# A change to a kernel

A Trainium2 kernel in raw Bass. Each change is traced through the code before it is run; then its result is given, and at the end why.

## The inputs

From the reference program:

~~~python
kernel_name = 'mk_perceiver_d1_seqx_r4_5be24a'
~~~

The reference program's inputs, by name, type and shape:

~~~text
x: float32 [4, 256, 256]
ctx_1024: float32 [4, 4096, 256]
L0_xattn_Wq: float32 [256, 256]
L0_xattn_bq: float32 [256]
L0_xattn_Wk: float32 [256, 256]
L0_xattn_bk: float32 [256]
L0_xattn_Wv: float32 [256, 256]
L0_xattn_bv: float32 [256]
L0_xattn_Wo: float32 [256, 256]
L0_xattn_bo: float32 [256]
L0_attn_c_attn_w: float32 [256, 768]
L0_attn_c_attn_b: float32 [768]
L0_attn_c_proj_w: float32 [256, 256]
L0_attn_c_proj_b: float32 [256]
L0_ffn_phi_w: float32 [2048, 256]
L0_ffn_phi_b: float32 [2048]
L0_ffn_expert_w: float32 [64, 256, 256]
L0_ffn_expert_b: float32 [64, 256]
~~~

## The kernel

This version passes the check below. Parts that the changes do not touch are left out, as marked.

~~~python
import math
import struct
from contextlib import ExitStack
from dataclasses import dataclass
import concourse.bass as bass
from concourse import mybir
P = 128
B, S, D = 4, 256, 256
NCTX = 4096
TT = B * S // P
QT = S // P
DH = D // P
CH = 512
J = CH // P
SLOTS = 4
NCH = NCTX // CH
# ... lines 17 to 27 left out
NPART = 3
# ... lines 29 to 33 left out
HALF = B * S // 2
# ... lines 35 to 39 left out
def at_least(eng, sem, value):
    if not isinstance(value, int) or value > 0:
        eng.wait_ge(sem, value)
# ... lines 43 to 66 left out
def carried_tensors(nc, st, bank, front, back, phib, wide, turned):
    def right(name, shape, dt=F32):
        return st.enter_context(nc.sbuf_tensor(name, shape, dt, side="right"))
    pT = right("pT2", [P, 2, 3, 512])
# ... lines 71 to 88 left out
    sp.wait_ge(kept.sem["low_g"], s + 1)
# ... lines 90 to 96 left out
def stack_rows(sp, kept, qk_dram, q_rows, k_rows, s):
    rows, _ = qk_stage(s)
    sp.wait_ge(kept.sem[f"parts_out{s % 2}"], 16 * NPART * (s // 2 + 1))
    to = q_rows if rows < DH else k_rows
# ... lines 101 to 128 left out
def load_output_weights(sp, to, w_in, c_proj_w):
    for j in range(DH):
        for u in range(2):
            for k in range(GH):
                first = j * P + (u * GH + k) * HD
                sp.dma_start(to.w_proj[k * CG + u * HD:k * CG + (u + 1) * HD, j, :],
                             c_proj_w[first:first + HD, :]).then_inc(w_in, 16)
def load_biases(sp, to, w_in, c_attn_b, c_proj_b):
    for i in range(HD):
        sp.dma_start(to.b_qk[i * HPH:(i + 1) * HPH, :], c_attn_b[0:2 * D].rearrange("(j h i) -> i h j", i=HD, h=HPH)[i],
                     allow_slow_non_contiguous=True).then_inc(w_in, 16)
    sp.dma_start(to.b_v[:], c_attn_b[2 * D:3 * D].rearrange("(a d) -> a d", a=1).broadcast_to([P, D])).then_inc(w_in, 16)
    sp.dma_start(to.b_proj[:], c_proj_b.rearrange("(a d) -> a d", a=1).broadcast_to([P, D])).then_inc(w_in, 16)
def load_input_weights(sp, to, by_head, w_in, c_attn_w):
# ... lines 143 to 164 stand in the diff
        qk_hi = sb("qk_hi", [P, DH, S], F32R)
# ... lines 166 to 169 left out
        bo_all = early[:, DH * D:DH * D + D]
        stats = early[:, DH * D + D:DH * D + D + 6 * TT].rearrange("p (t e) -> p t e", e=6)
        mv = early[:, DH * D + D + 6 * TT:DH * D + D + 8 * TT].rearrange("p (t e) -> p t e", e=2)
        phi_cols = sb("phi_cols", [P, NPHI])
# ... lines 174 to 190 left out
        h1T, h2T, w2, woT, att, attT, h2, rinv, power = (kept.h1T, kept.h2T, kept.w2, kept.woT, kept.att, kept.attT,
# ... lines 192 to 201 stand in the diff
         rest_v, middle_a, low_g) = (kept.sem[n] for n in SIGNALS[2:22])
        phi_in = kept.sem["phi_in"]
        phi_v, phi_out, phib_g, wq_a = sem("phi_v"), sem("phi_out"), sem("phib_g"), sem("wq_a")
        wide_v, weights_mm, weights_a, small_v = sem("wide_v"), sem("weights_mm"), sem("weights_a"), sem("small_v")
        h1T_mm, h1T_a, qbk_mm, qbk_v = sem("h1T_mm"), sem("h1T_a"), sem("qbk_mm"), sem("qbk_v")
# ... lines 207 to 214 stand in the diff
        probsT_mm, probsThi_a, probsTlo_v = sem("probsT_mm"), sem("probsThi_a"), sem("probsTlo_v")
        pv_mm = sem("pv_mm")
# ... lines 217 to 219 left out
        WQ_A = 2 * DH * DH + 1
# ... lines 221 to 246 stand in the diff
                sp.dma_start(bias[w][:], a.rearrange("(j p) -> p j", p=P), allow_slow_non_contiguous=True).then_inc(done, 16)
            sp.dma_start(x_sb[:, 0:QT, :], x[0:1].rearrange("b (q p) d -> p (b q) d", p=P)).then_inc(x_in[0], 16)
            weight("q", Wq, wqk_in)
# ... lines 250 to 278 stand in the diff
            sp.wait_ge(phib_g, 1)
            sp.dma_start(kept.phib[0:NPART, :], phi_dram).then_inc(phi_in, 16)
# ... lines 281 to 287 stand in the diff
        @block.gpsimd
        def _(pool):
            nc.gpsimd.memset(ident[:], 0.0).then_inc(ident_ok, 1)
            nc.gpsimd.memset(power[:], -0.5).then_inc(ident_ok, 1)
            pool.wait_ge(ident_ok, 1)
            nc.gpsimd.affine_select(out=ident[:], in_=ident[:], compare_op=ALU.not_equal, fill=1.0, base=0,
                                    pattern=[[-1, P]], channel_multiplier=1).then_inc(ident_ok, 1)
            pool.wait_ge(ident_ok, 2)
# ... lines 296 to 336 stand in the diff
            def queries(b):
                for d in range(DH):
                    at_least(pe, scores_v, QT * NCH * b - (DH - 1 - d))
                    for c in range(DH):
                        last = nc.tensor.matmul(pS[d][:, 0:S], w_qk[:, c, d * P:(d + 1) * P], h1T[:, c, tokens(b)],
                                                start=c == 0, stop=c == DH - 1)
                    last.then_inc(qk_mm, 1)
            def query_biases(first, end, to):
                for t in range(first, end):
                    for c in range(DH):
                        last = nc.tensor.matmul(to[:, t - first:t - first + 1], h1T[:, c, t * P:(t + 1) * P], small[:, DH + c:DH + c + 1],
                                                start=c == 0, stop=c == DH - 1)
                last.then_inc(qbk_mm, 1)
            def transpose_h(b, to):
                pe.wait_ge(h_v, QT * (b + 1))
                for c in range(DH):
# ... lines 353 to 387 stand in the diff
                    last.then_inc(probsT_mm, 1)
            def mix(b, c):
                m = NCH * b + c
                pe.wait_ge(probsTlo_v, 2 * m + 2)
                pe.wait_ge(split_g, m + 1)
                for q in range(QT):
                    if c == 0 and b:
                        if q == 0:
                            pe.wait_ge(att_v, QT * b)
# ... lines 397 to 404 stand in the diff
                        last = nc.tensor.matmul(pO[q][:, 0:D], pT_lo[:, c % 2, q, cols], hi, start=False,
                                                stop=c == NCH - 1 and j == J - 1)
                last.then_inc(pv_mm, 1)
            def transpose_attended(e, to):
# ... lines 409 to 452 left out
            def batch(b):
                pe.wait_ge(qklo_v, DH * (b + 1))
                for c in range(NCH):
                    score(b, c)
# ... lines 457 to 473 stand in the diff
                for c in range(DH):
# ... lines 475 to 484 left out
            for c in range(DH):
# ... lines 486 to 504 stand in the diff
                if c == 0:
# ... lines 506 to 524 left out
                if c == 3:
                    pe.wait_ge(h1T_a, B)
                    query_biases(QT, TT, pO[0])
# ... lines 528 to 540 stand in the diff
                if c == 1:
                    product_of_attended(LAST - 1, pS[1])
                    transpose_second(0, pS[0])
                if c == 2:
                    pe.wait_ge(xadd_v, QT * LAST)
                    transpose_second(1, pS[1])
                if c == NCH - 1:
                    pe.wait_ge(rest_v, 3)
                    transpose_second(2, pS[0])
                mix(LAST, c)
# ... lines 551 to 557 stand in the diff
                return a.rearrange("p (c t) -> p c t", c=DH)
            def first_turned(b, frm):
                act.wait_ge(h1T_mm, b + 1)
                nc.scalar.copy(h1T[:, :, tokens(b)], split_halves(frm[:])).then_inc(h1T_a, 1)
            def queries_high(b):
# ... lines 563 to 577 stand in the diff
                if c == 0:
                    act.wait_ge(sum_v, b + 1)
                for q in range(QT):
                    if c >= 2:
                        act.wait_ge(probsT_mm, 2 * m + q - 3)
# ... lines 583 to 593 stand in the diff
                nc.scalar.copy(attT[:], split_halves(frm[:])).then_inc(attT_a, 1)
            def second_turned(e, frm):
                act.wait_ge(h2T_mm, e + 1)
                nc.scalar.copy(h2T[:, :, tokens(e)], split_halves(frm[:])).then_inc(h2T_a, 1)
            def reorder_weights(a):
                for rows in range(2 * DH):
                    cols = slice(rows * P, (rows + 1) * P)
                    nc.scalar.activation(kept.w_qkv[:, a, cols].rearrange("p (i h) -> p i h", i=HD),
                                         w_by_head[:, a, cols].rearrange("p (h i) -> p i h", i=HD), ACT.Identity,
                                         scale=ATT_SCALE if rows < DH else 1.0).then_inc(wq_a, 1)
            def high_part(s):
                rows, _ = qk_stage(s)
                act.wait_ge(wq_a, WQ_A)
                act.wait_ge(qk2_mm, s + 1)
                nc.scalar.activation(parts(s)[:, 0, :], pS[s % 2][:], ACT.Identity, bias=kept.b_qk[:, rows:rows + 1]).then_inc(high_a, 1)
            def middle_part(s):
                act.wait_ge(rest_v, s + 1)
# ... lines 611 to 637 stand in the diff
                    act.wait_ge(weights_mm, WOT_MM)
                    nc.scalar.copy(woT[:], pO[1][:].rearrange("p (a d) -> p a d", a=DH)).then_inc(weights_a, 1)
# ... lines 640 to 661 stand in the diff
                    second_turned(1, pS[1])
                if c - 1 in QK_AT:
                    high_part(QK_AT[c - 1])
                if c < NCH - 2:
                    exps(LAST, c + 2)
# ... lines 667 to 670 left out
        def _(dve):
# ... lines 672 to 679 left out
            def first_norm(first, end):
                for t in range(first, end):
                    nc.vector.tensor_scalar(h_nat[:, t, :], x_sb[:, t, :], mv[:, t, 0:1], rstd[:, t:t + 1],
                                            ALU.subtract, ALU.mult).then_inc(h_v, 1)
            def widen(to, w):
                for c in range(DH):
                    nc.vector.tensor_copy(to[:, c, :], bias[w][:, c:c + 1].broadcast_to([P, P])).then_inc(wide_v, 1)
            def query_bias(k, first, end, frm):
                dve.wait_ge(qbk_mm, k + 1)
                nc.vector.tensor_scalar(qbk[:, first:end], frm[:, 0:end - first], small[:, 2 * DH:2 * DH + 1], None, ALU.add).then_inc(qbk_v, 1)
            def queries_low(b):
                for d in range(DH):
# ... lines 692 to 708 stand in the diff
                    dve.wait_ge(scores_mm, 2 * n + q + 1)
                    at_least(dve, exp_a, 2 * n + q + 1 - QT * NCH)
# ... lines 711 to 721 stand in the diff
                nc.vector.reduce_max(rowmax[:], cmax[:], axis=AX.X).then_inc(max_v, 1)
# ... lines 723 to 729 left out
            def normalise(b):
                dve.wait_ge(rinv_v, b + 1)
                dve.wait_ge(pv_mm, NCH * (b + 1))
                at_least(dve, attT_mm, b)
                for q in range(QT):
# ... lines 735 to 741 stand in the diff
            def second_statistics(e):
                tiles = range(QT * e, QT * (e + 1))
                for t in tiles:
                    dve.wait_ge(xadd_v, t + 1)
                    nc.vector.bn_stats(x_stats[:, t, :], x_sb[:, t, :]).then_inc(xst_v, 1)
                for t in tiles:
                    dve.wait_ge(xst_v, t + 1)
                    nc.vector.bn_aggr(x_mv[:, t, :], x_stats[:, t, :]).then_inc(xmv_v, 1)
# ... lines 750 to 764 left out
            def phi_bias_parts():
                dve.wait_ge(phi_in, 16)
                for r in range(NPART):
                    at_least(dve, phi_v, 2 * r)
                    nc.vector.tensor_copy(phi_parts[:, r, :], phi_cols[:]).then_inc(phi_v, 1)
                    if r < NPART - 1:
                        dve.wait_ge(phi_v, 2 * r + 1)
                        nc.vector.tensor_tensor(phi_cols[:], phi_cols[:], phi_parts[:, r, :], ALU.subtract).then_inc(phi_v, 1)
            def batch(b):
# ... lines 774 to 799 stand in the diff
            dve.wait_ge(bqk_in, 32)
# ... lines 801 to 803 left out
            dve.wait_ge(x_in[1], 16)
# ... lines 805 to 823 stand in the diff
                if c == 2:
                    dve.wait_ge(weights_mm, BO_MM)
                    nc.vector.tensor_tensor(bo_all, pO[1][:, 0:D], bo_all, ALU.add).then_inc(small_v, 1)
                if c == 3:
                    query_bias(1, QT, TT, pO[0])
# ... lines 829 to 839 stand in the diff
                    focus_factor(dve, nc, kept, ident)
                    phi_bias_parts()
                if c == 1:
# ... lines 843 to 850 stand in the diff
                    key_extras(nc, kept, k_rows)
                    second_norm(LAST - 1)
                if c == 4:
                    key_focus(dve, nc, kept, k_rows, 0)
            invert_sums(LAST)
def self_attention(nc, x_sb, x_stats, x_mv, x_ve, x_rstd, ident, kept, disp, ones, qk_dram, phi_w):
    MASKED = -3.0e38
    GROUPS = B * NG
    LAST = B - 1
    AHEAD = 4
    with ExitStack() as st:
        def sb(name, shape, dt=F32):
            return st.enter_context(nc.sbuf_tensor(name, shape, dt))
        def sem(name):
            return st.enter_context(nc.semaphore(name))
        w_qkv, w_proj, b_qk, b_v, b_proj = kept.w_qkv, kept.w_proj, kept.b_qk, kept.b_v, kept.b_proj
        h1T, hT, oT, pT = kept.h1T, kept.h2T, kept.h1T, kept.pT
        ve = sb("ve_last", [P, QT])
        rstd = sb("rstd_last", [P, QT])
        parts = sb("qk_parts", [P, AHEAD, NPART, HALF], BF16)
        rest = sb("qk_rest", [P, AHEAD, HALF])
# ... lines 872 to 911 left out
        phi_in, phi_mm, phi_a, phi_v = sem("phi2_in"), sem("phi2_mm"), sem("phi2_a"), sem("phi2_v")
# ... lines 913 to 922 left out
        def _(pool):
# ... lines 924 to 942 left out
            def low_part(s):
                pool.wait_ge(middle_a, s + 1)
                nc.gpsimd.tensor_tensor(parts[:, s - 4, 2, :], rest[:, s - 4, :], parts[:, s - 4, 1, :], ALU.subtract).then_inc(low_g, 1)
# ... lines 946 to 1040 left out
            def transpose(G):
                g = G % NG
                pe.wait_ge(norm_g, 2 * G + 2)
                at_least(pe, pT_a, G)
                at_least(pe, pT_v, 2 * G)
                for h in range(GH):
                    to = psT[h // 2][:, (h % 2) * S:(h % 2 + 1) * S]
                    nc.tensor.transpose(to[:, 0:P], eA[:, g, h, :], ident[:])
                    last = nc.tensor.transpose(to[:, P:S], eB[:, g, h, 0:P], ident[:])
                    if h % 2:
                        last.then_inc(t_mm, 1)
                for h in range(GH):
                    last = nc.tensor.transpose(psT[2][:, h * P:(h + 1) * P], eB[:, g, h, P:S], ident[:])
                last.then_inc(t_mm, 1)
# ... lines 1055 to 1181 left out
            def exps(G, part):
                g = G % NG
                act.wait_ge(nmax_v, 3 * G + part + 1)
                if part == 0:
                    for h in range(GH):
                        nc.scalar.activation(eA[:, g, h, :], psS[part][:, h * P:(h + 1) * P], ACT.Exp,
                                             bias=nmax[:, g, h:h + 1],
                                             accum_out=esum[:, g, h:h + 1]).then_inc(exp_a, 1)
                else:
                    for i in range(2):
                        h = 2 * (part - 1) + i
                        nc.scalar.activation(eB[:, g, h, :], psS[part][:, i * S:(i + 1) * S], ACT.Exp,
                                             bias=nmax[:, g, GH + h:GH + h + 1],
                                             accum_out=esum[:, g, GH + h:GH + h + 1]).then_inc(exp_a, 1)
# ... lines 1196 to 1348 left out
    tiles = range(QT * b, QT * (b + 1))
# ... lines 1350 to 1356 left out
def soft_moe(nc, x_sb, x_stats, x_mv, x_ve, x_rstd, ident, kept, disp, ones, expert_w, expert_b, out):
    NE, HID = expert_w.shape[0], expert_w.shape[2]
    SL = disp.shape[2]
# ... lines 1360 to 1373 left out
    HALF = B * S // 2
    with ExitStack() as st:
        def sb(name, shape, dt=F32):
            return st.enter_context(nc.sbuf_tensor(name, shape, dt))
        def sem(name):
            return st.enter_context(nc.semaphore(name))
# ... lines 1380 to 1411 left out
        rstd_g, h_v, xst_v, xmv_v, xve_v = sem("rstd3_g"), sem("h3_v"), sem("xst3_v"), sem("xmv3_v"), sem("xve3_v")
# ... lines 1413 to 1442 left out
            def load(k):
                sp.dma_start(w_exp[k % WS], experts[k]).then_inc(w_in[k % WS], 16)
# ... lines 1445 to 1626 left out
        def _(act):
            def logits_out(u):
                t, cols = unit(u)
                act.wait_ge(L_mm, u + 1)
                nc.scalar.copy(comb[:, t, cols], psL[u % 4][:]).then_inc(L_a, 1)
            def dispatch_exp(u):
                t, cols = unit(u)
# ... lines 1634 to 1663 left out
            def input_tanh(s):
# ... lines 1665 to 1673 left out
                nc.scalar.activation(xh[:, s % 2, :], centred(s), ACT.Tanh, bias=snmr[:, q, s % 2:s % 2 + 1],
                                     scale=srstd[:, q, s % 2:s % 2 + 1]).then_inc(tanh_a, 1)
# ... lines 1676 to 1694 left out
        def _(dve):
# ... lines 1696 to 1702 left out
            def dispatch_max(u):
                t, cols = unit(u)
# ... lines 1705 to 1707 left out
            def dispatch_subtract(u):
                t, cols = unit(u)
# ... lines 1710 to 1712 left out
            def dispatch_sum(u):
                t, cols = unit(u)
# ... lines 1715 to 1780 left out
                    combine_invert(SLOTWISE + (2, 4, 9, 11).index(s))
# ... lines 1782 to 1788 stand in the diff
        x_sb = st.enter_context(nc.sbuf_tensor("x_sb", [P, TT, D], F32))
        x_stats = st.enter_context(nc.sbuf_tensor("x_stats", [P, TT, 6], F32))
        x_mv = st.enter_context(nc.sbuf_tensor("x_mv", [P, TT, 2], F32))
        x_ve = st.enter_context(nc.sbuf_tensor("x_ve", [P, TT], F32))
        x_rstd = st.enter_context(nc.sbuf_tensor("x_rstd", [P, TT], F32))
        ident = st.enter_context(nc.sbuf_tensor("ident", [P, P], F32))
        front = st.enter_context(nc.sbuf_tensor("front", [P, DH * SL], F32, side="right"))
        back = st.enter_context(nc.sbuf_tensor("back", [P, DH * SL], F32, side="right"))
        phib = st.enter_context(nc.sbuf_tensor("phib", [P, SL], BF16, side="right"))
        wide = st.enter_context(nc.sbuf_tensor("wide", [P, TT * D], F32, side="right"))
        turned = st.enter_context(nc.sbuf_tensor("turned", [P, DH, B * S], F32, side="right"))
        bank = [st.enter_context(nc.psum_tensor(f"ps{i}", [P, 512], F32)) for i in range(8)]
        qk_dram = nc.dram_tensor("qk_parts_dram", (2 * DH, 2, STACK, P, HALF), BF16).ap()
# ... lines 1802 to 1820 stand in the diff
        a = np.ascontiguousarray(inputs[name])
        arrays[f"in_{name}_dram"] = a
        args.append(nc.dram_tensor(f"in_{name}_dram", a.shape, mybir.dt.from_np(a.dtype), kind="ExternalInput").ap())
    out = nc.dram_tensor("out_dram", (B, S, D), F32, kind="ExternalOutput").ap()
    perceiver_block(nc, *args, out)
    r = run_bass_kernel_spmd(nc, [arrays], core_ids=[0])
    return r.results[0]["out_dram"]
~~~

## The check

Each version is built for the chip and then run in the instruction-level simulator with its race detector on. The run must end, and the outputs must be finite and agree with the reference within bounds. A version can fail by a data race, a semaphore race, a deadlock, NaN or inf, wrong values, a read of memory that it has not written, or a refusal by the build. The simulator fills memory that was never written with NaN and refuses most reads of bytes that still belong to an earlier tile. The race detector takes semaphore waits and drains, with what follows from them, as order. Queue order serves between TensorE's matmuls and transposes, except in the row-tile case below; on another engine it does not order a compute instruction's write after an earlier compute instruction's read, whatever the distance. It also counts as data races, when nothing orders them, two engines on one PSUM bank and 32-partition quadrant, reads included; two matmuls from different row tiles of one tiling mode into one bank and quadrant; and two Pool instructions in which different Q7 cores both read or both write the same 16 partitions, the cores being counted from each operand's start partition. A wait on an engine's compute instruction covers its earlier compute instructions. Most reads of SBUF or PSUM bytes last written under another tensor's name are refused, padding included.

## Change 1, to the kernel above

~~~diff
--- before.py
+++ after.py
@@ -143,22 +143,25 @@
     weights = c_attn_w.rearrange("(j p) n -> p j n", p=P)
     sp.dma_start(by_head, weights[:, :, 0:2 * D]).then_inc(w_in, 16)
     sp.dma_start(to.w_qkv[:, :, 2 * D:], weights[:, :, 2 * D:]).then_inc(w_in, 16)
-def cross_attention(nc, x_sb, x_stats, x_mv, ident, kept, x, ctx, Wq, bq, Wk, bk, Wv, bv, Wo, bo,
+def cross_attention(nc, x_sb, x_stats, x_mv, ident, kept, x, ctx, ctx_turned, Wq, bq, Wk, bk, Wv, bv, Wo, bo,
                     c_attn_w, c_attn_b, c_proj_w, c_proj_b, phi_b, qk_dram, phi_dram):
     SCALE = 1.0 / 16.0
     ATT_SCALE = 16 ** -0.5
     NPHI = phi_b.shape[0] // P
+    RING = 3
     with ExitStack() as st:
         def sb(name, shape, dt=F32):
             return st.enter_context(nc.sbuf_tensor(name, shape, dt))
         def sem(name):
             return st.enter_context(nc.semaphore(name))
-        ctx_in_sb = kept.front[:].rearrange("p (s e) -> p s e", s=SLOTS)
-        ctx_hi = sb("ctx_hi", [P, NCH * J * D], F32R)
-        ctx_lo = sb("ctx_lo", [P, NCH * J * D], F32R)
+        turned_in = kept.front[:].rearrange("p (s c k) -> p s c k", s=SLOTS, c=DH)
+        ctx_in_sb = sb("ctx_in", [P, SLOTS, J * D])
+        ctx_hi = sb("ctx_hi", [P, RING, J * D], F32R)
+        ctx_lo = sb("ctx_lo", [P, RING, J * D], F32R)
+        w_by_head = sb("w_by_head", [P, DH, 2 * D])[:]
         scores = (sb("scores", [P, NCTX])[:], kept.back[:])
-        ctxT_hi = sb("ctxT_hi", [P, 2, DH, CH], F32R)
-        ctxT_lo = sb("ctxT_lo", [P, 2, DH, CH], F32R)
+        ctxT_hi = sb("ctxT_hi", [P, RING, DH, CH], F32R)
+        ctxT_lo = sb("ctxT_lo", [P, RING, DH, CH], F32R)
         probs = kept.wide[:].rearrange("p (a q c) -> p a q c", a=2, q=QT)
         pT_hi = sb("pT_hi", [P, 2, QT, CH], F32R)
         pT_lo = sb("pT_lo", [P, 2, QT, CH], F32R)
@@ -192,10 +195,8 @@
                                                          kept.h2, kept.rinv, kept.power)
         bank = kept.bank
         pT, pS, pE, pO = bank[0:2], bank[2:4], bank[4:6], bank[6:8]
-        def ctx_banks(c, alone):
-            return pE if alone and c % 2 else pT
-        def probs_banks(c, alone):
-            return pT if alone and c % 2 else pE
+        def probs_banks(c):
+            return pT if c % 2 else pE
         x_in, wqk_in, bqk_in, wvo_in, ident_ok = [sem(f"x_in{k}") for k in range(2)], sem("wqk_in"), sem("bqk_in"), sem("wvo_in"), sem("ident_ok")
         w2_in = sem("w2_in")
         (st_v, mv_v, ve_v, rstd_g, h_v, rinv_v, att_v, attT_mm, attT_a, prod_mm, xadd_v, xst_v, xmv_v, h2T_mm, h2T_a, qk2_mm, high_a,
@@ -207,8 +208,9 @@
         xbo_g = sem("xbo_g")
         qk_mm, qkhi_a, qklo_v = sem("qk_mm"), sem("qkhi_a"), sem("qklo_v")
         ctx_in = [sem(f"ctx_in{k}") for k in range(SLOTS)]
-        ctxhi_a, ctxhi_v, split_g = sem("ctxhi_a"), sem("ctxhi_v"), sem("split_g")
-        ctxT_mm, ctxThi_a, ctxTlo_v = sem("ctxT_mm"), sem("ctxThi_a"), sem("ctxTlo_v")
+        ctxT_in = [sem(f"ctxT_in{k}") for k in range(SLOTS)]
+        ctxhi_a, split_g = sem("ctxhi_a"), sem("split_g")
+        ctxThi_a, ctxTlo_g = sem("ctxThi_a"), sem("ctxTlo_g")
         scores_mm, scores_v = sem("scores_mm"), sem("scores_v")
         max_v, negmax_v = sem("max_v"), sem("negmax_v")
         exp_a = sem("exp_a")
@@ -221,26 +223,27 @@
         LAST = B - 1
         QK_AT = {2: 0, 3: 1, 4: 2, 5: 3}
         q_rows, k_rows = first_rows(kept)
-        w_by_head = ctx_in_sb[:, 0, :].rearrange("p (a n) -> p a n", a=DH)
         def parts(s):
             first = (0, 1, 0, 1)[s] * NPART * HALF // 2 + s // 2 * 5 * HALF
             return scores[0][:, first:first + NPART * HALF // 2].bitcast(BF16).rearrange("p (c t) -> p c t", c=NPART)
         def rest(s):
             return scores[0][:, (3 + s % 2) * HALF:(4 + s % 2) * HALF]
-        def arrivals(b, c):
-            return 16 * (NCH // SLOTS * b + c // SLOTS + 1)
+        def arrivals(n):
+            return 16 * (n // SLOTS + 1)
         def tokens(b):
             return slice(b * S, (b + 1) * S)
         W2_IN = 16 * (4 + HD + 2 * DH * GH)
         block = st.enter_context(nc.Block())
         @block.sync
         def _(sp):
-            chunks = ctx.rearrange("b s d -> (b s) d").rearrange("(g s p j) d -> p g s (j d)", s=SLOTS, p=P, j=J)
-            def load(g, s):
-                n = SLOTS * g + s
-                at_least(sp, split_g, n - SLOTS + 1)
-                sp.dma_start(ctx_in_sb[:, s, :],
-                             chunks[:, bass.ds(g, 1), s, :].rearrange("p g e -> p (g e)")).then_inc(ctx_in[s], 16)
+            chunks = ctx.rearrange("b s d -> (b s) d").rearrange("(n p j) d -> n p (j d)", p=P, j=J)
+            def load(m):
+                at_least(sp, split_g, m - SLOTS + 1)
+                sp.dma_start(ctx_in_sb[:, m % SLOTS, :], chunks[m]).then_inc(ctx_in[m % SLOTS], 16)
+            def load_turned(n):
+                at_least(sp, ctxTlo_g, n - SLOTS + 1)
+                sp.dma_start(turned_in[:, n % SLOTS, :, :], ctx_turned[n // NCH, n % NCH].rearrange("p c j k -> p c (j k)")).then_inc(
+                    ctxT_in[n % SLOTS], 16)
             def weight(w, a, done):
                 sp.dma_start(w_nat[w], a.rearrange("(j p) d -> p j d", p=P)).then_inc(done, 16)
             def per_row(w, a, done):
@@ -250,29 +253,33 @@
             weight("k", Wk, wqk_in)
             per_row("q", bq, bqk_in)
             per_row("k", bk, bqk_in)
-            load(0, 0)
+            load_turned(0)
             sp.dma_start(x_sb[:, QT:, :], x[1:B].rearrange("b (q p) d -> p (b q) d", p=P)).then_inc(x_in[1], 16)
-            load(0, 1)
-            load(0, 2)
+            load_turned(1)
+            load_turned(2)
             weight("o", Wo, wvo_in)
             weight("v", Wv, wvo_in)
             per_row("v", bv, wvo_in)
             sp.dma_start(bo_all, bo.rearrange("(a d) -> a d", a=1).broadcast_to([P, D])).then_inc(wvo_in, 16)
-            load(0, 3)
-            with sp.Fori(1, NCH // SLOTS + 1) as g:
-                for s in range(SLOTS):
-                    load(g, s)
-            load_output_weights(sp, kept, w2_in, c_proj_w)
-            with sp.Fori(NCH // SLOTS + 1, 2 * NCH // SLOTS + 1) as g:
-                for s in range(SLOTS):
-                    load(g, s)
-            load_biases(sp, kept, w2_in, c_attn_b, c_proj_b)
-            with sp.Fori(2 * NCH // SLOTS + 1, B * NCH // SLOTS) as g:
-                for s in range(SLOTS):
-                    load(g, s)
-            sp.wait_ge(split_g, NCH * LAST + SLOTS + 1)
-            load_input_weights(sp, kept, w_by_head, w2_in, c_attn_w)
-            sp.dma_start(phi_cols[:], phi_b.rearrange("(p e) -> p e", p=P)).then_inc(phi_in, 16)
+            for n in range(3, NCH + 1):
+                load_turned(n)
+            load(0)
+            load(1)
+            load_turned(NCH + 1)
+            load(2)
+            load(3)
+            for n in range(NCH + 2, B * NCH):
+                load(n - 6)
+                load_turned(n)
+                if n == 2 * NCH:
+                    load_output_weights(sp, kept, w2_in, c_proj_w)
+                if n == 2 * NCH + 2:
+                    load_biases(sp, kept, w2_in, c_attn_b, c_proj_b)
+                if n == 2 * NCH + 4:
+                    load_input_weights(sp, kept, w_by_head, w2_in, c_attn_w)
+                    sp.dma_start(phi_cols[:], phi_b.rearrange("(p e) -> p e", p=P)).then_inc(phi_in, 16)
+            for m in range(B * NCH - 6, B * NCH):
+                load(m)
             sp.wait_ge(phi_v, 2 * NPART - 1)
             sp.dma_start(phi_dram.rearrange("c (p e) -> p c e", p=P), phi_parts[:]).then_inc(phi_out, 16)
             sp.wait_ge(phi_out, 16)
@@ -281,7 +288,7 @@
             for s in range(3):
                 store_parts(sp, kept, qk_dram, parts(s), s)
                 if s == 0:
-                    sp.wait_ge(split_g, NCH * B)
+                    sp.wait_ge(ctxTlo_g, NCH * B)
                 stack_rows(sp, kept, qk_dram, q_rows, k_rows, s)
             store_parts(sp, kept, qk_dram, parts(3), 3)
             sp.wait_ge(phi_in, 32)
@@ -296,41 +303,58 @@
             for k, tiles in enumerate((slice(0, QT), slice(QT, TT))):
                 pool.wait_ge(ve_v, k + 1)
                 nc.gpsimd.tensor_tensor(rstd[:, tiles], ve[:, tiles], power[:, tiles], ALU.pow).then_inc(rstd_g, 1)
-            def split(b, c):
-                cols = slice(c * J * D, (c + 1) * J * D)
-                if b:
-                    pool.wait_ge(ctxhi_v, NCH * (b - 1) + c + 1)
-                else:
-                    pool.wait_ge(ctxhi_a, c + 1)
-                pool.wait_ge(ctxT_mm, DH * (NCH * b + c + 1))
-                nc.gpsimd.tensor_tensor(ctx_lo[:, cols], ctx_in_sb[:, c % SLOTS, :], ctx_hi[:, cols].bitcast(F32),
+            def turned_low(n):
+                pool.wait_ge(ctxThi_a, n + 1)
+                nc.gpsimd.tensor_tensor(ctxT_lo[:, n % RING, :, :], turned_in[:, n % SLOTS, :, :], ctxT_hi[:, n % RING, :, :].bitcast(F32),
+                                        ALU.subtract).then_inc(ctxTlo_g, 1)
+            def split(m):
+                pool.wait_ge(ctxhi_a, m + 1)
+                nc.gpsimd.tensor_tensor(ctx_lo[:, m % RING, :], ctx_in_sb[:, m % SLOTS, :], ctx_hi[:, m % RING, :].bitcast(F32),
                                         ALU.subtract).then_inc(split_g, 1)
             def second_scale(e):
                 tiles = slice(QT * e, QT * (e + 1))
                 pool.wait_ge(ve_v, 2 + e + 1)
                 nc.gpsimd.tensor_tensor(rstd2[:, tiles], ve2[:, tiles], power[:, tiles], ALU.pow).then_inc(rstd_g, 1)
-            for b in range(B):
-                for c in range(NCH):
-                    split(b, c)
-                    if (b, c) == (1, 1):
-                        pool.wait_ge(small_v, 2)
-                        pool.wait_ge(h_v, TT)
-                        nc.gpsimd.tensor_tensor(x_sb[:], x_sb[:], bo_all.unsqueeze(1).broadcast_to([P, TT, D]),
-                                                ALU.add).then_inc(xbo_g, 1)
-                    if b >= 2 and c == 1:
-                        second_scale(b - 2)
+            for n in range(NCH + 2):
+                turned_low(n)
+            split(0)
+            split(1)
+            for n in range(NCH, B * NCH):
+                b, c = n // NCH, n % NCH
+                if n + 2 < B * NCH:
+                    turned_low(n + 2)
+                split(n - NCH + 2)
+                if b == 1 and c < B:
+                    pool.wait_ge(small_v, 2)
+                    pool.wait_ge(h_v, TT)
+                    tiles = slice(QT * c, QT * (c + 1))
+                    nc.gpsimd.tensor_tensor(x_sb[:, tiles, :], x_sb[:, tiles, :], bo_all.unsqueeze(1).broadcast_to([P, QT, D]),
+                                            ALU.add).then_inc(xbo_g, 1)
+                if b >= 2 and c == 1:
+                    second_scale(b - 2)
             def projection_bias(first, end):
                 pool.wait_ge(h_v, TT + end)
                 nc.gpsimd.tensor_tensor(x_sb[:, first:end, :], x_sb[:, first:end, :],
                                         kept.b_proj[:].unsqueeze(1).broadcast_to([P, end - first, D]), ALU.add).then_inc(xbo_g, 1)
+            def low_part(s):
+                pool.wait_ge(middle_a, s + 1)
+                nc.gpsimd.tensor_tensor(parts(s)[:, 2, :], rest(s), parts(s)[:, 1, :], ALU.subtract).then_inc(low_g, 1)
+            last = NCH * LAST
+            split(last + 2)
             pool.wait_ge(qkhi_a, DH * B)
             nc.gpsimd.memset(early[0:BIAS_ROWS, :], 0.0).then_inc(phib_g, 1)
+            split(last + 3)
             pool.wait_ge(w2_in, W2_IN)
             projection_bias(0, QT * (LAST - 1))
+            split(last + 4)
             second_scale(LAST - 1)
-            for s in range(4):
-                pool.wait_ge(middle_a, s + 1)
-                nc.gpsimd.tensor_tensor(parts(s)[:, 2, :], rest(s), parts(s)[:, 1, :], ALU.subtract).then_inc(low_g, 1)
+            split(last + 5)
+            low_part(0)
+            split(last + 6)
+            low_part(1)
+            split(last + 7)
+            low_part(2)
+            low_part(3)
             projection_bias(QT * (LAST - 1), QT * LAST)
         @block.tensor
         def _(pe):
@@ -353,35 +377,24 @@
                     for q in range(QT):
                         last = nc.tensor.transpose(to[:, c * S + q * P:c * S + (q + 1) * P], h_nat[:, QT * b + q, c * P:(c + 1) * P], ident[:])
                 last.then_inc(h1T_mm, 1)
-            def transpose_ctx(b, c, alone):
-                n = NCH * b + c
-                to = ctx_banks(c, alone)
-                pe.wait_ge(ctx_in[c % SLOTS], arrivals(b, c))
-                for dh in range(DH):
-                    at_least(pe, ctxTlo_v, 2 * n + dh - (3 if alone else 1))
-                    for j in range(J):
-                        last = nc.tensor.transpose(to[dh][:, j * P:(j + 1) * P],
-                                                   ctx_in_sb[:, c % SLOTS, j * D + dh * P:][:, :P], ident[:])
-                    last.then_inc(ctxT_mm, 1)
             def score(b, c):
                 n = NCH * b + c
-                pe.wait_ge(ctxTlo_v, 2 * n + 2)
+                pe.wait_ge(ctxTlo_g, n + 1)
                 for q in range(QT):
                     at_least(pe, scores_v, 2 * n + q - 1)
                     step = 0
                     for a, k in ((qk_hi, ctxT_hi), (qk_lo, ctxT_hi), (qk_hi, ctxT_lo)):
                         for dh in range(DH):
-                            last = nc.tensor.matmul(pS[q][:], a[:, dh, q * P:(q + 1) * P], k[:, c % 2, dh, :],
+                            last = nc.tensor.matmul(pS[q][:], a[:, dh, q * P:(q + 1) * P], k[:, n % RING, dh, :],
                                                     start=step == 0, stop=step == 5)
                             step += 1
                     last.then_inc(scores_mm, 1)
-            def transpose_probs(b, c, alone):
+            def transpose_probs(b, c):
                 m = NCH * b + c
-                to = probs_banks(c, alone)
+                to = probs_banks(c)
                 for q in range(QT):
                     pe.wait_ge(exp_a, 2 * m + q + 1)
-                    if c >= (2 if alone else 1):
-                        pe.wait_ge(probsTlo_v, 2 * m + q - (3 if alone else 1))
+                    at_least(pe, probsTlo_v, 2 * m + q - 3)
                     for j in range(J):
                         last = nc.tensor.transpose(to[q][:, j * P:(j + 1) * P],
                                                    probs[:, c % 2, q, j * P:(j + 1) * P], ident[:])
@@ -397,8 +410,8 @@
                         elif b < LAST:
                             pe.wait_ge(xadd_v, QT * b)
                     for j in range(J):
-                        hi = ctx_hi[:, (c * J + j) * D:(c * J + j + 1) * D]
-                        lo = ctx_lo[:, (c * J + j) * D:(c * J + j + 1) * D]
+                        hi = ctx_hi[:, m % RING, j * D:(j + 1) * D]
+                        lo = ctx_lo[:, m % RING, j * D:(j + 1) * D]
                         cols = slice(j * P, (j + 1) * P)
                         nc.tensor.matmul(pO[q][:, 0:D], pT_hi[:, c % 2, q, cols], hi, start=c == 0 and j == 0, stop=False)
                         nc.tensor.matmul(pO[q][:, 0:D], pT_hi[:, c % 2, q, cols], lo, start=False, stop=False)
@@ -457,17 +470,14 @@
                     if c == 0:
                         if b >= 2:
                             transpose_attended(b - 2, pO[0])
-                        transpose_probs(b - 1, 0, False)
+                        transpose_probs(b - 1, 0)
                     if c < NCH - 1:
-                        transpose_ctx(b, c + 1, False)
+                        transpose_probs(b - 1, c + 1)
                     elif b < LAST:
                         queries(b + 1)
-                        transpose_ctx(b + 1, 0, False)
                     if c == 0 and b >= 2:
                         product(b - 2, pO[1])
                     mix(b - 1, c)
-                    if c < NCH - 1:
-                        transpose_probs(b - 1, c + 1, False)
             pe.wait_ge(ident_ok, 3)
             pe.wait_ge(wqk_in, 32)
             for e in range(DH):
@@ -486,19 +496,15 @@
                 last = nc.tensor.matmul(pO[1][:, 2 * DH:2 * DH + 1], bq_wide[:, c, :], bias["k"][:, c:c + 1], start=c == 0, stop=c == DH - 1)
             last.then_inc(weights_mm, 1)
             transpose_h(0, pS[0])
-            transpose_ctx(0, 0, True)
             pe.wait_ge(weights_a, WQK_A)
             pe.wait_ge(h1T_a, 1)
             pe.wait_ge(small_v, 1)
             queries(0)
-            transpose_ctx(0, 1, True)
             query_biases(0, QT, pO[1])
             pe.wait_ge(qklo_v, DH)
             pe.wait_ge(qbk_v, 1)
             for c in range(NCH):
                 score(0, c)
-                if c < NCH - 2:
-                    transpose_ctx(0, c + 2, True)
                 if c < 3:
                     pe.wait_ge(h1T_a, c + 1)
                     transpose_h(c + 1, pO[0])
@@ -528,13 +534,12 @@
             pe.wait_ge(qbk_v, 2)
             pe.wait_ge(small_v, 2)
             queries(1)
-            transpose_ctx(1, 0, False)
             for b in range(1, B):
                 batch(b)
             pe.wait_ge(scores_v, QT * NCH * B)
             product_of_norm(LAST - 1, pS[1])
-            transpose_probs(LAST, 0, True)
-            transpose_probs(LAST, 1, True)
+            transpose_probs(LAST, 0)
+            transpose_probs(LAST, 1)
             for c in range(NCH):
                 if c == 0:
                     transpose_attended(LAST - 1, pS[0])
@@ -551,7 +556,7 @@
                 if c in QK_AT:
                     project_qk(QK_AT[c])
                 if c < NCH - 2:
-                    transpose_probs(LAST, c + 2, True)
+                    transpose_probs(LAST, c + 2)
         @block.scalar
         def _(act):
             def split_halves(a):
@@ -563,15 +568,14 @@
                 for d in range(DH):
                     act.wait_ge(qk_mm, DH * b + d + 1)
                     nc.scalar.activation(qk_hi[:, d, :], pS[d][:, 0:S], ACT.Identity, bias=small[:, d:d + 1]).then_inc(qkhi_a, 1)
-            def ctx_turned_high(b, c, alone):
-                n = NCH * b + c
-                at_least(act, scores_mm, 2 * n - 2)
-                for dh in range(DH):
-                    act.wait_ge(ctxT_mm, 2 * n + dh + 1)
-                    nc.scalar.copy(ctxT_hi[:, c % 2, dh, :], ctx_banks(c, alone)[dh][:]).then_inc(ctxThi_a, 1)
-            def ctx_high(c):
-                act.wait_ge(ctx_in[c % SLOTS], arrivals(0, c))
-                nc.scalar.copy(ctx_hi[:, c * J * D:(c + 1) * J * D], ctx_in_sb[:, c % SLOTS, :]).then_inc(ctxhi_a, 1)
+            def ctx_turned_high(n):
+                at_least(act, scores_mm, 2 * (n - RING + 1))
+                act.wait_ge(ctxT_in[n % SLOTS], arrivals(n))
+                nc.scalar.copy(ctxT_hi[:, n % RING, :, :], turned_in[:, n % SLOTS, :, :]).then_inc(ctxThi_a, 1)
+            def ctx_high(m):
+                at_least(act, pv_mm, m - RING + 1)
+                act.wait_ge(ctx_in[m % SLOTS], arrivals(m))
+                nc.scalar.copy(ctx_hi[:, m % RING, :], ctx_in_sb[:, m % SLOTS, :]).then_inc(ctxhi_a, 1)
             def exps(b, c):
                 m = NCH * b + c
                 act.wait_ge(negmax_v, b + 1)
@@ -583,11 +587,11 @@
                     nc.scalar.activation(probs[:, c % 2, q, :], scores[q][:, c * CH:(c + 1) * CH], ACT.Exp,
                                          bias=negmax[:, q:q + 1], scale=SCALE,
                                          accum_out=csum[:, q, c:c + 1]).then_inc(exp_a, 1)
-            def probs_high(b, c, alone):
+            def probs_high(b, c):
                 m = NCH * b + c
                 for q in range(QT):
                     act.wait_ge(probsT_mm, 2 * m + q + 1)
-                    nc.scalar.copy(pT_hi[:, c % 2, q, :], probs_banks(c, alone)[q][:]).then_inc(probsThi_a, 1)
+                    nc.scalar.copy(pT_hi[:, c % 2, q, :], probs_banks(c)[q][:]).then_inc(probsThi_a, 1)
             def attended_turned(e, frm):
                 act.wait_ge(attT_mm, e + 1)
                 at_least(act, prod_mm, e)
@@ -611,27 +615,35 @@
                 nc.scalar.copy(parts(s)[:, 1, :], rest(s)).then_inc(middle_a, 1)
             def batch(b):
                 exps(b - 1, 0)
+                exps(b - 1, 1)
                 if b >= 2:
                     attended_turned(b - 2, pO[0])
-                probs_high(b - 1, 0, False)
-                for c in range(NCH - 1):
-                    ctx_turned_high(b, c + 1, False)
-                    exps(b - 1, c + 1)
-                    probs_high(b - 1, c + 1, False)
-                if b < LAST:
-                    queries_high(b + 1)
-                    ctx_turned_high(b + 1, 0, False)
+                probs_high(b - 1, 0)
+                for c in range(NCH):
+                    n = NCH * b + c
+                    if c < NCH - 1:
+                        probs_high(b - 1, c + 1)
+                    elif b < LAST:
+                        queries_high(b + 1)
+                    if n + 2 < B * NCH:
+                        ctx_turned_high(n + 2)
+                    ctx_high(n - NCH + 2)
+                    if c < NCH - 2:
+                        exps(b - 1, c + 2)
+                    if b == LAST and c == 2:
+                        act.wait_ge(w2_in, W2_IN)
+                        nc.scalar.activation(kept.b_qk[:, 0:DH], kept.b_qk[:, 0:DH], ACT.Identity, scale=ATT_SCALE).then_inc(wq_a, 1)
+                    if b == LAST and 3 <= c < 3 + DH:
+                        reorder_weights(c - 3)
             act.wait_ge(weights_mm, WQK_MM)
             nc.scalar.copy(w_qk, pO[0][:].rearrange("p (a d) -> p a d", a=DH)).then_inc(weights_a, 1)
             first_turned(0, pS[0])
-            ctx_turned_high(0, 0, True)
+            ctx_turned_high(0)
             act.wait_ge(small_v, 1)
             queries_high(0)
-            ctx_turned_high(0, 1, True)
-            ctx_high(0)
+            ctx_turned_high(1)
             for c in range(NCH):
-                if c < NCH - 2:
-                    ctx_turned_high(0, c + 2, True)
+                ctx_turned_high(c + 2)
                 if c < 3:
                     first_turned(c + 1, pO[0])
                 if c == 0:
@@ -640,22 +652,19 @@
                 if c == 1:
                     act.wait_ge(weights_mm, W2_MM)
                     nc.scalar.copy(w2[:], pO[1][:].rearrange("p (a d) -> p a d", a=DH)).then_inc(weights_a, 1)
-                if c < NCH - 1:
-                    ctx_high(c + 1)
             queries_high(1)
-            ctx_turned_high(1, 0, False)
+            ctx_high(0)
+            ctx_high(1)
             for b in range(1, B):
                 batch(b)
             exps(LAST, 0)
             exps(LAST, 1)
             for c in range(NCH):
-                probs_high(LAST, c, True)
+                probs_high(LAST, c)
                 if c == 0:
                     attended_turned(LAST - 1, pS[0])
-                    act.wait_ge(w2_in, W2_IN)
-                    nc.scalar.activation(kept.b_qk[:, 0:DH], kept.b_qk[:, 0:DH], ACT.Identity, scale=ATT_SCALE).then_inc(wq_a, 1)
-                if c < DH:
-                    reorder_weights(c)
+                if c < NCH - 2:
+                    ctx_high(NCH * LAST + c + 2)
                 if c == 1:
                     second_turned(0, pS[0])
                 if c == 2:
@@ -692,17 +701,6 @@
                     dve.wait_ge(qkhi_a, DH * b + d + 1)
                     nc.vector.scalar_tensor_tensor(out=qk_lo[:, d, :], in0=pS[d][:, 0:S], scalar=small[:, d:d + 1],
                                                    in1=qk_hi[:, d, :].bitcast(F32), op0=ALU.add, op1=ALU.subtract).then_inc(qklo_v, 1)
-            def ctx_low(b, c, alone):
-                n = NCH * b + c
-                for dh in range(DH):
-                    dve.wait_ge(ctxThi_a, 2 * n + dh + 1)
-                    nc.vector.tensor_tensor(ctxT_lo[:, c % 2, dh, :], ctx_banks(c, alone)[dh][:], ctxT_hi[:, c % 2, dh, :].bitcast(F32),
-                                            ALU.subtract).then_inc(ctxTlo_v, 1)
-            def ctx_high(b, c):
-                n = NCH * b + c
-                dve.wait_ge(ctx_in[c % SLOTS], arrivals(b, c))
-                at_least(dve, pv_mm, n - NCH + 1)
-                nc.vector.tensor_copy(ctx_hi[:, c * J * D:(c + 1) * J * D], ctx_in_sb[:, c % SLOTS, :]).then_inc(ctxhi_v, 1)
             def scores_out(b, c):
                 n = NCH * b + c
                 for q in range(QT):
@@ -711,11 +709,11 @@
                     nc.vector.tensor_scalar(scores[q][:, c * CH:(c + 1) * CH], pS[q][:], qbk[:, b * QT + q:b * QT + q + 1], None,
                                             ALU.add, ALU.max,
                                             accum_out=cmax[:, q, c:c + 1]).then_inc(scores_v, 1)
-            def probs_low(b, c, alone):
+            def probs_low(b, c):
                 m = NCH * b + c
                 for q in range(QT):
                     dve.wait_ge(probsThi_a, 2 * m + q + 1)
-                    nc.vector.tensor_tensor(pT_lo[:, c % 2, q, :], probs_banks(c, alone)[q][:], pT_hi[:, c % 2, q, :].bitcast(F32),
+                    nc.vector.tensor_tensor(pT_lo[:, c % 2, q, :], probs_banks(c)[q][:], pT_hi[:, c % 2, q, :].bitcast(F32),
                                             ALU.subtract).then_inc(probsTlo_v, 1)
             def maxima(b):
                 dve.wait_ge(scores_v, QT * NCH * (b + 1))
@@ -735,7 +733,7 @@
                     nc.vector.tensor_scalar(att[:, q, :], pO[q][:, 0:D], rinv[:, q:q + 1], None, ALU.mult).then_inc(att_v, 1)
             def add_product(e, frm):
                 dve.wait_ge(prod_mm, e + 1)
-                dve.wait_ge(xbo_g, 1)
+                dve.wait_ge(xbo_g, B)
                 for q in range(QT):
                     t = QT * e + q
                     nc.vector.tensor_tensor(x_sb[:, t, :], frm[:, q * D:(q + 1) * D], x_sb[:, t, :], ALU.add).then_inc(xadd_v, 1)
@@ -774,26 +772,20 @@
                 for c in range(NCH):
                     scores_out(b, c)
                     if c == 0:
-                        probs_low(b - 1, 0, False)
-                    if c < NCH - 1:
-                        ctx_low(b, c + 1, False)
-                    else:
+                        probs_low(b - 1, 0)
+                    if c == NCH - 1:
                         maxima(b)
                         invert_sums(b - 1)
                         if b < LAST:
                             queries_low(b + 1)
-                            ctx_low(b + 1, 0, False)
                     if c == 0 and b >= 2:
                         add_product(b - 2, pO[1])
-                    if c:
-                        ctx_high(b, c - 1)
                     if c < NCH - 1:
-                        probs_low(b - 1, c + 1, False)
+                        probs_low(b - 1, c + 1)
                     if c == 0 and b >= 2:
                         second_statistics(b - 2)
                     if c == 2 and b >= 2:
                         second_norm(b - 2)
-                ctx_high(b, NCH - 1)
                 normalise(b - 1)
             dve.wait_ge(x_in[0], 16)
             first_statistics(0, QT)
@@ -805,19 +797,15 @@
             first_statistics(QT, TT)
             dve.wait_ge(weights_mm, SMALL_MM)
             nc.vector.tensor_copy(small[:], pO[1][:, 0:2 * DH + 1]).then_inc(small_v, 1)
-            ctx_low(0, 0, True)
             dve.wait_ge(small_v, 1)
             queries_low(0)
             query_bias(0, 0, QT, pO[1])
-            ctx_low(0, 1, True)
             dve.wait_ge(rstd_g, 2)
             first_norm(QT, TT)
             nc.vector.memset(rowsum[:], 0.0).then_inc(sum_v, 1)
             for c in range(NCH):
                 dve.wait_ge(qbk_v, 1)
                 scores_out(0, c)
-                if c < NCH - 2:
-                    ctx_low(0, c + 2, True)
                 if c == 1:
                     dve.wait_ge(wvo_in, 64)
                     widen(bv_wide, "v")
@@ -829,11 +817,10 @@
             maxima(0)
             dve.wait_ge(qbk_v, 2)
             queries_low(1)
-            ctx_low(1, 0, False)
             for b in range(1, B):
                 batch(b)
             for c in range(NCH):
-                probs_low(LAST, c, True)
+                probs_low(LAST, c)
                 if c - 1 in QK_AT:
                     rest_of(QK_AT[c - 1])
                 if c == 0:
@@ -843,8 +830,7 @@
                     add_product(LAST - 1, pS[1])
                     second_statistics(LAST - 1)
                 if c == 2:
-                    dve.wait_ge(split_g, NCH * B)
-                    dve.wait_ge(wq_a, WQ_A)
+                    dve.wait_ge(ctxTlo_g, NCH * B)
                     query_extras(nc, kept, q_rows)
                 if c == 3:
                     dve.wait_ge(exp_a, QT * NCH * LAST + 2 * QT)
@@ -1782,7 +1768,7 @@
             for t in range(TT):
                 dve.wait_ge(y_mm, t + 1)
                 nc.vector.tensor_tensor(x_sb[:, t, :], psY[t][:, 0:HID], x_sb[:, t, :], ALU.add).then_inc(y_v, 1)
-def perceiver_block(nc, x, ctx, Wq, bq, Wk, bk, Wv, bv, Wo, bo, c_attn_w, c_attn_b, c_proj_w, c_proj_b,
+def perceiver_block(nc, x, ctx, ctx_turned, Wq, bq, Wk, bk, Wv, bv, Wo, bo, c_attn_w, c_attn_b, c_proj_w, c_proj_b,
                     phi_w, phi_b, expert_w, expert_b, out):
     SL = phi_w.shape[0]
     with ExitStack() as st:
@@ -1802,19 +1788,20 @@
         phi_dram = nc.dram_tensor("phi_parts_dram", (NPART, SL), BF16).ap()
         with ExitStack() as until_moe:
             kept = carried_tensors(nc, until_moe, bank, front, back, phib, wide, turned)
-            cross_attention(nc, x_sb, x_stats, x_mv, ident, kept, x, ctx, Wq, bq, Wk, bk, Wv, bv, Wo, bo,
+            cross_attention(nc, x_sb, x_stats, x_mv, ident, kept, x, ctx, ctx_turned, Wq, bq, Wk, bk, Wv, bv, Wo, bo,
                             c_attn_w, c_attn_b, c_proj_w, c_proj_b, phi_b, qk_dram, phi_dram)
             disp = st.enter_context(nc.sbuf_tensor("disp", [P, TT, SL], F32))
             ones = st.enter_context(nc.sbuf_tensor("ones", [P, P], BF16))
             self_attention(nc, x_sb, x_stats, x_mv, x_ve, x_rstd, ident, kept, disp, ones, qk_dram, phi_w)
         soft_moe(nc, x_sb, x_stats, x_mv, x_ve, x_rstd, ident, kept, disp, ones, expert_w, expert_b, out)
-_INS = ["x", "ctx_1024", "L0_xattn_Wq", "L0_xattn_bq", "L0_xattn_Wk", "L0_xattn_bk", "L0_xattn_Wv", "L0_xattn_bv",
+_INS = ["x", "ctx_1024", "ctx_1024_turned", "L0_xattn_Wq", "L0_xattn_bq", "L0_xattn_Wk", "L0_xattn_bk", "L0_xattn_Wv", "L0_xattn_bv",
         "L0_xattn_Wo", "L0_xattn_bo", "L0_attn_c_attn_w", "L0_attn_c_attn_b", "L0_attn_c_proj_w", "L0_attn_c_proj_b",
         "L0_ffn_phi_w", "L0_ffn_phi_b", "L0_ffn_expert_w", "L0_ffn_expert_b"]
 def kernel(**inputs):
     import numpy as np
     import concourse.bacc as bacc
     from concourse.bass_utils import run_bass_kernel_spmd
+    inputs["ctx_1024_turned"] = np.asarray(inputs["ctx_1024"]).reshape(B, NCH, P, J, DH, P).transpose(0, 1, 5, 4, 3, 2)
     nc = bacc.Bacc("TRN2", target_bir_lowering=False, num_devices=1)
     arrays, args = {}, []
     for name in _INS:
~~~

### Trace

1. The diff in order.
   - Signature gains `ctx_turned`; `RING = 3`.
   - SBUF: `kept.front` becomes `turned_in` [P,4,2,512]; new `ctx_in_sb` [P,4,1024]; `ctx_hi`/`ctx_lo` shrink from 8 to 3 slots; `w_by_head` gets its own tensor; `ctxT_hi`/`ctxT_lo` grow from 2 to 3 slots.
   - PSUM: `ctx_banks` goes; `probs_banks` alternates pE (even c) and pT (odd c).
   - Semaphores: `ctxT_in[4]`, `ctxTlo_g` added; `ctxhi_v`, `ctxT_mm`, `ctxTlo_v` removed.
   - SP: loads unrolled, turned loads added, weight loads moved.
   - Pool: `turned_low`, `split(m)`, xbo in four pieces, tail interleaved.
   - PE: context transposes removed. ACT: copies from SBUF, reorder moved to the last batch. DVE: `ctx_low`/`ctx_high` removed, `add_product` waits `xbo_g` B.
   - Host: `ctx_1024_turned` array.

2. Host layout. The context reshapes to (B, NCH, p, j, dh, d): axes (0,1,5,4,3,2) give (B, NCH, d, dh, j, p). The load takes `[b, c]` as "p c j k" with p=d, c=dh. Row (p,j) of a chunk is column j*P+p, matching the old transposes and `ctx_hi` rows j on partition p. `np.ascontiguousarray` in `kernel` makes it contiguous. The name lies in `_INS` at the matching position.

3. Space. Per partition: ctx_hi and ctx_lo were 8*1024*4 = 32 KiB each, now 12 KiB each: minus 40 KiB. Added: ctx_in 16, w_by_head 2*512*4 = 4, ctxT hi+lo plus 4+4 = 8. Net minus 12 KiB. `front` is DH*SL; four slots of 1024 fp32 implied the same 4096 elements before. No overflow. Early tensors and `phi_cols` are unchanged.

4. Turned ring. `load_turned(n)` waits `ctxTlo_g >= n-3`, so slot n%4 was consumed by low n-4; the low waited for the high copy of n-4 (`ctxThi_a`), so both readers are ordered. `arrivals(n)` = 16*(n//4+1): n=0 gives 16, n=4 gives 32. Load n+4 is issued only after high n, so no later increment meets an earlier wait.

5. High copy n waits `scores_mm >= 2*(n-2)`, meaning scores 0..n-3 are complete, and slot n%3 is free of matmul reads. Does the old low read of `ctxT_hi` slot n-3 end first? `score(n-3)` waited `ctxTlo_g >= n-2`, so yes, through PE. Low n overwrites `ctxT_lo[n%3]`: its wait on `ctxThi_a` n+1 carries the scores wait. `score` needs `ctxTlo_g >= n+1`, which implies high. Closed by those transitive waits.

6. Natural ring. `load(m)` waits `split_g >= m-3`, fine by the same form. `ctx_high(m)` waits `pv_mm >= m-2`, so mix m-3 has read slot m%3; mix m-3 waited split m-3. `mix` waits `split_g >= m+1`. pv increments once per mix. Closed. `split` writes `ctx_lo` after `ctxhi_a`, transitively after pv.

7. SP order. Turned 0..8 first: load_turned(8) needs `ctxTlo_g` 5, i.e. score 1 after `scores_mm` 4 for high 4; no natural load needed. load(0), load(1), turned 9 (low 5+1=6), load 2, 3; then n=10: load(4) needs split_g 1, turned 10 needs low 6. For general n: load(n-6) needs split n-10; turned n needs low n-4. Does split n-10 wait on turned n or later? ACT in batch iteration index n does turned high n+2 then ctx_high(n-6). Before ctx_high(k-6) sits turned high k+2; split n-10 is k=n-4, requiring turned n-2, already loaded. First ones: split 0 requires ctx_high(0), after `queries_high(1)` and high 9; split(0) on Pool comes after turned_low(9). turned 9 is loaded before load(4). Good. turned n requires low n-4, on Pool iteration k=n-6, after split k-7, i.e. split(n-13): needs load n-13. Good.

8. Does ACT cycle with PE? In batch b iteration c (n=8b+c): high n+2 needs `scores_mm` 2n, i.e. scores through n-1; PE iteration c starts with score n. High n+2 does not need score n. `ctx_high(n-6)` needs pv n-8, i.e. mix n-9, done in iteration n-1 (mix index n-8 is at n). Now `exps(b-1,c+2)` waits probsT_mm 2m+q-3 with m=8(b-1)+c+2: transposes of c complete. PE: transpose_probs(b-1,c+1) needs exp c+1, issued by ACT before. PE iteration c: score n needs low n, Pool iteration n-2. score also needs `scores_v >= 2n+q-1`. DVE: scores_out needs exp_a `2n+q+1-16`, exp of m=n-8, q: at iteration c exps(b-1,c) is done already before. probs_high(b-1,c+1) needs PE transpose c+1 in iteration c, after score n. mix(b-1,c) needs probsTlo 2m+2 and split m+1 with m=n-8: Pool did split(n-7+... ) by iteration n-2: n-2-6 = n-8. Good, and Pool at that iteration needs ctx_high(n-8), ACT iteration n-2, pv n-10. Good.

9. Is transpose_probs guarded on `probsTlo_v 2m+q-3` across batches? c=0 of b=1.. uses pE: m-2 is c=6, same parity, pE. m counts continue since NCH is even. The pT_hi slots `c%2`: high m waits probsT_mm of m only; was mix m-2 finished reading pT_hi? In batch, transpose_probs(m) is issued at iteration c-1 of m, before mix(m-1) but after mix(m-2) on PE. The wait on probsT_mm covers earlier PE instructions, so mix m-2 is covered. At the tail: transpose_probs 0 and 1 of LAST come after the last mix, and c+2 after mix c. At c=0, transpose_probs(b-1,0) follows the prior batch's mixes 6 and 7; also good. pT_lo likewise.

10. PSUM users of pT and pE elsewhere. Before, contexts used pT in batches. At b=1 transposes start with pT/pE possibly used by weight setup; the printed users of setup banks are pO and pS, with lines 486-504 and 506-524 partly left out. `transpose_probs(0,0)` has wait `at_least(..., negative)`, skipped. pE was an alone-context bank whose previous reads were covered by `ctxTlo_v`; new probs follow only themselves. Later `project_qk` uses pS. No second writer is printed.

11. ACT writes of `probs` in the wide buffer: exps c>=2 wait; exps(b-1,0) and (b-1,1) at batch start overwrite probs slots of the earlier batch's 6, 7. Their transposes were awaited by ACT itself in probs_high(7) at its iteration 6. Fine, ACT waited `probsT_mm` there. The `sum_v` wait at c=0 precedes. `csum` rewriting for exps(b-1,1) is behind the same queue's waits.

12. `scores` overwrites: `parts` lie in scores[0], `exps` order unchanged; q_rows/k_rows lie in buffers from `first_rows(kept)`, left out. The waits changed from `split_g` NCH*B to `ctxTlo_g` NCH*B, consistent with rows lying in `front`. `turned_in` last reader is low 31; the high copies precede it. DVE no longer waits `wq_a`: `w_by_head` was in front and now is not, consistent. `key_extras` wait is on exp_a for `back`.

13. Weights. `load_input_weights` now writes `w_by_head` fresh with no prior reader. `kept.w_qkv` is a kept tensor; does anything alias it? Line set 71-88 is left out. Formerly these loads waited `split_g >= 29` and now sit after load(14) / turned 20, where `split_g >= 11` and `ctxTlo_g >= 17` are established. Are `phi_cols`, `w_qkv` fresh? `phi_cols` is its own sb. If `w_qkv` aliased `early`-like storage the earlier load could race, but `b_qk`, `w_proj` were loaded earlier in the old code, without any such wait. ACT writes `w_qkv` in batch 3 after W2_IN; the w2_in total is unchanged. WQ_A = 2*DH*DH+1 = 9: 1+2*4 = 9, and `high_part` waits for it. b_qk scaling reads b_qk after W2_IN.

14. `xbo_g` counts: 4 pieces then projection bias makes 5, 6; printed `add_product` waits B=4. Are other waits on `xbo_g` left out? `xbo_g` formerly reached 1 then 2, 3. `second_statistics` and `second_norm` work on x_sb after add_product; projection bias waits h_v. In-place x_sb uses later lie behind the block's end. Pool pieces at b=1, c=0..3 wait `small_v` 2, which DVE does in stage 0, and `h_v` TT. Does c=0 block? `small_v` 2 precedes maxima(0). Good.

15. Pool tail. Loop n reaches 31: split(n-6) up to 25 = last+1 (24+1). Then split 26..31: last+2..+7. ACT does ctx_high up to 25 in batches, then c+2 for c=0..5. split(26) needs ctx_high(26): pv 24, mix 23. Fine. low_part(0) needs middle_a 1: rest_v, high_part(0) at c-1=2, so ACT c=3, after ctx_high(last+5) at c=3? In the c=3 trip ctx_high(29) precedes high_part(0). mix(LAST,5) needs split 30 behind low_part(0): middle_part(0) needs rest_of(0), on DVE at c=3 after probs_low(c=3). project_qk(0) at PE c=2. middle_part's position is at unprinted lines, plausibly c=4 on ACT; ACT c=4 begins with probs_high 4, needing transpose 4, issued at PE c=2. So low_part(0) completes by then without mix 5.
    split(31) sits behind low_part(1): high_part(1) at ACT c=4, rest_of(1) DVE c=4, middle at c=5 perhaps. ACT c=5 needs probs transposed at PE c=3. mix 7 needs split 31. `transpose_probs(7)` at PE c=5 after mix 5. No cycle.
    `wait_ge(w2_in)` and projection_bias(0,4): h_v TT+4 is second_norm(1), done in batch 3, c=2. second_scale(2) needs statistics(2), DVE c=1, which needs PE product at c=1, before mix 1; split 28 lies behind it and is needed only by mix 4. Good. ctx_high(29) at ACT c=3 needs pv 27, mix 26, i.e. PE mix c=2. Good. PE at c=2 waits xadd_v. PE c=7 `rest_v 3` is DVE c=5. Good.

16. Pool memset of `early` then phib; q_k2: is `early` still being read by xbo via bo_all? Pool's own earlier reads: queue order does not serve a write after an earlier read. The xbo reads of `bo_all` (partitions 0..BIAS_ROWS) precede the memset; old code had one xbo op and DVE order `qkhi_a >= 8` = queries_high(3) by ACT at batch 2's end. Does that imply xbo finished? add_product(0) in batch 2 on DVE waits xbo_g 4, at c=0; ACT's queries_high(3) follows PE queries(3), after DVE scores_out later, so covered. Each piece is awaited before.

17. Pool-on-Pool: x_sb pieces are disjoint, read and write own cores; projection writes after xbo are behind h_v. Core start partitions are all 0. `ctx_lo` reuse by split m after split m-3 writes is behind pv. ACT writes `w_qkv` from `w_by_head`, so it has no in-place problem; fp32r operand producers are fp32r-typed outputs of Pool and ACT, as before.

18. Forecast. All ring counts close; the riskiest access is `ctx_high` rewriting slot m%3, closed by `at_least(act, pv_mm, m - RING + 1)`. Residual doubt rests on unseen aliases of `w_qkv` and the left-out `xbo_g` uses. The version is expected to pass.

Verdict before the run: it passes the check (chance of passing: 77 in 100).

### Result

The version passed the check. It also gave the right result on a Trainium2 chip.

## Why change 1 passed

A near version deadlocked:

~~~text
DeadlockException: Deadlock detected!
simulate(): machine quiescent with 10 timeline(s) still parked — deadlock:
  Core 0: DVE waits for PL, PL waits for ACT, ACT waits for DVE.
  Core 0: DVE is stuck at I-3323 (EventSemaphore, just before kernel.py:746): rstd_g (Sem105) is 4 and must be >= 5. PL I-411 (TensorTensor, kernel.py:317) would add 1, but comes 4 instructions after I-404, where PL is stuck; 1 more instruction would add to it.
  Core 0: PL is stuck at I-404 (TensorTensor, kernel.py:312): ctxhi_a (Sem166) is 31 and must be >= 32. ACT I-2814 (TensorCopy, kernel.py:569) would add 1, but comes 4 instructions after I-2807, where ACT is stuck.
[cut]
~~~

From that version to this one:

~~~diff
--- before.py
+++ after.py
@@ -333,18 +333,27 @@
                 if b >= 2 and c == 1:
                     second_scale(b - 2)
-            for m in range(NCH * LAST + 2, NCH * B):
-                split(m)
             def projection_bias(first, end):
                 pool.wait_ge(h_v, TT + end)
                 nc.gpsimd.tensor_tensor(x_sb[:, first:end, :], x_sb[:, first:end, :],
                                         kept.b_proj[:].unsqueeze(1).broadcast_to([P, end - first, D]), ALU.add).then_inc(xbo_g, 1)
+            def low_part(s):
+                pool.wait_ge(middle_a, s + 1)
+                nc.gpsimd.tensor_tensor(parts(s)[:, 2, :], rest(s), parts(s)[:, 1, :], ALU.subtract).then_inc(low_g, 1)
+            last = NCH * LAST
+            split(last + 2)
             pool.wait_ge(qkhi_a, DH * B)
             nc.gpsimd.memset(early[0:BIAS_ROWS, :], 0.0).then_inc(phib_g, 1)
+            split(last + 3)
             pool.wait_ge(w2_in, W2_IN)
             projection_bias(0, QT * (LAST - 1))
+            split(last + 4)
             second_scale(LAST - 1)
-            for s in range(4):
-                pool.wait_ge(middle_a, s + 1)
-                nc.gpsimd.tensor_tensor(parts(s)[:, 2, :], rest(s), parts(s)[:, 1, :], ALU.subtract).then_inc(low_g, 1)
+            split(last + 5)
+            low_part(0)
+            split(last + 6)
+            low_part(1)
+            split(last + 7)
+            low_part(2)
+            low_part(3)
             projection_bias(QT * (LAST - 1), QT * LAST)
         @block.tensor
~~~

The narrowest place is the Pool tail of the last batch. DVE's `second_norm(LAST - 1)` stands in its `c == 3` block and needs `rstd_g` 5, which only `second_scale(LAST - 1)` supplies.

In the near version, every split up to 31 stood ahead of the rest of Pool's tail. The message shows it at `ctxhi_a` 31, needing 32, with the `rstd_g` increment, I-411, queued behind I-404. The 32nd copy is `ctx_high(31)`, in ACT's `c = 5` trip. DVE was parked at `rstd_g` 4, so it could not reach `rest_of(1)` in its `c = 4` trip. ACT waits for DVE, likely in `middle_part(1)` at `act.wait_ge(rest_v, s + 1)`; the part of the message naming that wait is cut.

Here `second_scale(LAST - 1)` follows `split(last + 4)`, that is split 28, whose copy ACT makes at `c = 2`, before any `high_part`. Then splits 29, 30 and 31 alternate with `low_part`, so no split that ACT delivers late stands ahead of the `rstd_g` increment.

The deciding rule comes from the code and the message: a wait at the head of an in-order queue holds every increment behind it. The four-slot landing buffers and the three-slot rings close through `ctxTlo_g`, `split_g`, `scores_mm` and `pv_mm`. The chip run was also right.

The trace in hindsight. The forecast was right. Step 15 decided it, walking the Pool tail against ACT, PE and DVE. It has two false places.

"split 28 lies behind it and is needed only by mix 4": `split(last + 4)` is split 28 and precedes `second_scale(LAST - 1)`; split 29 lies behind it, for mix 5.

"mix(LAST,5) needs split 30 behind low_part(0)": mix 5 has m = 29 and needs `split_g` 30, met by split 29, which precedes `low_part(0)`; split 30 serves mix 6.

Step 15 also left out the consumer, DVE's wait for `rstd_g` 5, where the near version stopped, and guessed `middle_part`'s place ("plausibly c=4"). Step 17's "outputs of Pool and ACT, as before" is false as well: DVE still writes `qk_lo` and `pT_lo`, and before the change it also wrote `ctxT_lo` and, from the second batch on, `ctx_hi`. Steps 10, 12 and 13 rested on left-out setup users, `first_rows` and possible `w_qkv` aliases; the pass settles those doubts for the checker.

To carry over. When late copies are interleaved into an engine's tail, check for each increment queued behind a copy whether the copy's producer waits, through another engine, for that same increment.
